# A change to a kernel

A Trainium2 kernel in Tile for eight cores. Each change is traced through the code before it is run; then its result is given, and at the end why.

## The inputs

From the reference program:

~~~python
kernel_name = 'mk_conv_preact_d2_conv_nchw64_ce596e'
_drawn_inputs = setup_float32
def setup_float32(seed: int = 0):
    np.random.seed(seed)
    _w = jnp.asarray
    def _rec_inputs():
        import jax
        import jax.numpy as jnp
        _gk = jax.random.key(0)
        x = 1.508e-05 + 1 * jax.random.normal(jax.random.fold_in(_gk, 1), (16, 64, 256, 256), jnp.float32)
        return x
    x = _rec_inputs()
    def _L0_conv_setup():
        import jax, jax.numpy as jnp
        import numpy as np
        from jax import lax
        EPS = 1e-08
        def _depthwise_sobel(x):
            c = x.shape[1]
            kx = jnp.array([[-1.0, 0.0, 1.0], [-2.0, 0.0, 2.0], [-1.0, 0.0, 1.0]], dtype=x.dtype)
            ky = jnp.array([[1.0, 2.0, 1.0], [0.0, 0.0, 0.0], [-1.0, -2.0, -1.0]], dtype=x.dtype)
            wx = jnp.tile(kx[None, None], (c, 1, 1, 1))
            wy = jnp.tile(ky[None, None], (c, 1, 1, 1))
            dn = lax.conv_dimension_numbers(x.shape, wx.shape, ('NCHW', 'OIHW', 'NCHW'))
            gx = lax.conv_general_dilated(x, wx, window_strides=(1, 1), padding='SAME', dimension_numbers=dn, feature_group_count=c)
            gy = lax.conv_general_dilated(x, wy, window_strides=(1, 1), padding='SAME', dimension_numbers=dn, feature_group_count=c)
            return jnp.sqrt(gx * gx + gy * gy + EPS)
        key = jax.random.key(0)
        x = jax.random.normal(key, (16, 64, 256, 256), dtype=jnp.float32)
        return {'x': x}
    _L0_conv_all = _L0_conv_setup()
    _L0_conv_in = {k: v for k, v in _L0_conv_all.items() if k in ()}
    del _L0_conv_all
    def _L1_conv_setup():
        import jax, jax.numpy as jnp
        import numpy as np
        NC = 64
        B, H, W = (32, 128, 128)
        key = jax.random.key(0)
        kx, = jax.random.split(key, 1)
        x = jax.random.normal(kx, (B, NC, H, W), dtype=jnp.float32)
        exp_param = jnp.eye(NC, dtype=jnp.float32)[:, :, None, None]
        bias = jnp.zeros((NC, 1, 1), dtype=jnp.float32)
        return {'x': x, 'exp_param': exp_param, 'bias': bias}
    _L1_conv_all = _L1_conv_setup()
    _L1_conv_in = {k: v for k, v in _L1_conv_all.items() if k in ('exp_param', 'bias', )}
    del _L1_conv_all
    return {
        "x": x,
        "L1_conv_exp_param": _L1_conv_in["exp_param"],
        "L1_conv_bias": _L1_conv_in["bias"],
    }
def setup_float32(seed=0):
    import zlib
    import numpy as np
    out = dict(_drawn_inputs(seed))
    spreads = {'L1_conv_bias': (0.0, 0.419)}
    factors = {}
    for name, (base, spread) in spreads.items():
        noise = np.random.default_rng([zlib.crc32(name.encode()), seed]).standard_normal(out[name].shape)
        drawn = base * np.exp(spread * noise) if base else spread * noise
        out[name] = jnp.asarray(drawn.astype(out[name].dtype))
    for name, factor in factors.items():
        out[name] = (out[name] * factor).astype(out[name].dtype)
    return out
def setup_inputs():
    return {k: jnp.asarray(v).astype(jnp.bfloat16) for k, v in setup_float32(0).items()}
~~~

## The kernel

This version passes the check below.

~~~python
import contextlib
import math
import numpy as np
import concourse.bass as bass
import concourse.tile as tile
from concourse import mybir
from concourse.libnrt import get_dma_mask_from_physical, logical_to_physical_core_id
BF = mybir.dt.bfloat16
F32 = mybir.dt.float32
AF = mybir.ActivationFunctionType
ALU = mybir.AluOpType
NB = 16
C = 64
W = 256
RPC = 32
HR = 16
WP = W + 2
NPX = HR * W
CH = 1024
NCH = NPX // CH
ND = 6
NG = 8
NP = 4
NX = 4
DEPTH = 3
CREDIT = 4.0
SLACK = 0.1
GROUPS = [list(range(8))]
def input_shard_spec():
    return {}
def _tables():
    ident = np.eye(128, dtype=np.float32)
    ch = np.arange(128) % C
    grp = (ch[:, None] // 2 == ch[None, :] // 2).astype(np.float32) / 32.0
    flags = np.ones((8, 128, 2), dtype=np.float32)
    flags[0, :64, 0] = 0.0
    flags[7, 64:, 1] = 0.0
    return ident, grp, flags
def _credit_signals():
    table = [()] * 128
    for base in range(0, 128, 8):
        zero = logical_to_physical_core_id(base, 0)
        to = []
        for q in range(1, 8):
            one = logical_to_physical_core_id(base + q, 0)
            mask = get_dma_mask_from_physical(zero, one)
            engines = [e for e in range(16) if mask >> e & 1]
            to.append((one, engines[q % len(engines)]))
        table[zero] = tuple(to)
    return tuple(table)
COST = dict(
    conv=("PE", 2.36, "p", None), square=("ACT", 0.92, "sq", "p"), add=("DVE", 0.34, None, "sq"),
    stats1=("DVE", 0.6, None, None), mag_ln=("ACT", 1.13, "ls", None), mag_exp=("ACT", 0.95, None, "ls"),
    x1=("DVE", 0.6, None, None), stats2=("DVE", 0.6, None, None), aggr1=("DVE", 0.12, None, None), pack1=("DVE", 0.13, None, None),
    aggr2=("DVE", 0.12, None, None), pack2=("DVE", 0.13, None, None), exch1=("POOL", 0.1, None, None), exch2=("POOL", 0.1, None, None),
    tot1=("PE", 0.15, "sm", None), sum1=("DVE", 0.1, None, "sm"), pads=("DVE", 0.13, None, None), cols=("DVE", 0.15, None, None),
    var1=("DVE", 0.13, None, None), fix0=("DVE", 0.26, None, None), fix17=("DVE", 0.26, None, None), edge=("DVE", 0.34, None, None),
    eps1=("DVE", 0.07, None, None), inv1=("DVE", 0.07, None, None),
    d=("POOL", 3.5, None, None), load=("POOL", 2.0, None, None), **{"pass": ("POOL", 0.4, None, None)}, tot2=("PE", 0.15, "sm", None),
    sum2=("DVE", 0.1, None, "sm"), var2=("DVE", 0.13, None, None), scales=("ACT", 0.55, None, None), shift=("DVE", 0.1, None, None),
    y=("DVE", 0.46, "y", None), bias=("DVE", 0.4, None, None), ln=("ACT", 1.04, None, None),
    mm=("PE", 0.53, "p", None), exp=("ACT", 0.93, None, "p"), o=("DVE", 0.6, None, "y"), send=("POOL", 0.4, None, None),
)
BUFS = dict(p=3, sq=3, ls=1, sm=2, y=2)
BIAS = {"aggr2": 5, "bias": -2, "var2": 5, "square": 25, "ln": 5, "shift": -20, "mag_ln": 0, "conv": -1, "o": -13, "x1": -17, "cols": -1, "pack2": 10, "exp": 7, "mag_exp": 4, "tot1": 20, "load": -17, "pack1": -14, "scales": -18, "eps1": 23, "var1": 2, "inv1": -6, "sum2": 24, "fix17": -16, "y": 21, "d": -6, "pads": 28, "add": 0, "exch1": 2, "aggr1": 0, "mm": 18, "exch2": 15, "fix0": 21, "stats1": -6, "sum1": -4, "edge": -15, "stats2": -10, "tot2": -6}
URGENT = {}
HOP = 0.13
GATHER = 7.0
EARLY = 3.0
FLIGHT = 6.5
STORE = 5.85
FINE, PAIRS, WIDE = {0: 2, 2: 2, 4: 2, 6: 1, 7: 1}, {0: 2, 2: 2, 4: 2, 6: 2}, {0: 4, 4: 2, 6: 2}
S_PARTS = [FINE, FINE] + [WIDE] * (NB - 3) + [FINE]
HALF, WHOLE = {0: 1, 1: 1, 2: 1, 3: 1}, {0: 2, 2: 2}
B_PARTS = [HALF] * 2 + [WHOLE] * (NB - 3) + [HALF]
def _x1_parts(i):
    parts = {}
    for k, n in S_PARTS[i].items():
        for a in range(k, k + n, 2):
            parts[a] = (k, min(2, k + n - a))
    return parts
def _cost(key):
    name, i = key[:2]
    cost = COST[name][1]
    if name in ("mag_ln", "mag_exp"):
        cost += 0.43 * (S_PARTS[i][key[2]] - 2)
    if name == "ln":
        cost += 0.86 * (B_PARTS[i][key[2]] - 1)
    if name == "x1" and _x1_parts(i)[key[2]][1] == 1:
        cost -= 0.27
    return cost
def _graph():
    deps = {}
    def op(key, *after):
        deps[key] = [one if isinstance(one[-1], float) else (one, HOP) for one in after if one]
    for k in range(2, 8):
        op(("stats1", 1, k))
    for i in range(NB):
        head = [("cols", i), ("edge", i)] if i else []
        for k in range(8):
            op(("conv", i, k), *head, ("d", i, k // 4) if i else None)
            op(("square", i, k), ("conv", i, k))
            op(("add", i, k), ("square", i, k))
            if i + 2 < NB:
                op(("stats1", i + 2, k), (("pass", i + 2), 4.0) if i + 2 >= NX else (("load", i + 2), 9.0) if i + 2 > 2 else None)
        for k, n in S_PARTS[i].items():
            op(("mag_ln", i, k), *(("add", i, a) for a in range(k, k + n)), ("inv1", i) if i else None)
            op(("mag_exp", i, k), ("mag_ln", i, k))
        for a, (k, n) in _x1_parts(i).items():
            op(("x1", i, a), ("mag_exp", i, k))
            for b in range(a, a + n):
                op(("stats2", i, b), ("x1", i, a))
        for q, n in B_PARTS[i].items():
            op(("ln", i, q), *(("y", i, p) for p in range(q, q + n)))
            for p in range(q, q + n):
                op(("mm", i, p), ("ln", i, q))
        for q in range(4):
            op(("y", i, q), ("shift", i), ("y", i, q - 1) if q % 2 else None)
            op(("bias", i, q), ("y", i, q), ("stats2", i, 2 * q), ("stats2", i, 2 * q + 1))
            op(("exp", i, q), ("mm", i, q))
            op(("o", i, q), ("exp", i, q), ("bias", i, q))
        op(("aggr2", i), *(("stats2", i, k) for k in range(8)))
        op(("pack2", i), ("aggr2", i))
        op(("exch2", i), ("pack2", i))
        op(("tot2", i), (("exch2", i), GATHER if i else EARLY))
        op(("sum2", i), ("tot2", i))
        op(("var2", i), ("sum2", i))
        op(("scales", i), ("var2", i))
        op(("shift", i), ("scales", i))
        if i:
            op(("aggr1", i), *(("stats1", i, k) for k in range(2 if i == 1 else 0, 8)))
            op(("pack1", i), ("aggr1", i))
            op(("exch1", i), ("pack1", i))
            op(("tot1", i), (("exch1", i), GATHER if i > 2 else EARLY))
            op(("sum1", i), ("tot1", i))
            op(("pads", i), ("sum1", i))
            op(("cols", i), ("sum1", i), ("aggr1", i))
            op(("fix0", i), ("pads", i))
            op(("fix17", i), ("pads", i))
            op(("edge", i), ("fix0", i), ("fix17", i), ("conv", i - 2, 7) if i > 1 else None)
            op(("var1", i), ("sum1", i))
            op(("eps1", i), ("var1", i))
            op(("inv1", i), ("eps1", i))
            for h in range(2):
                there = (("pass", i), 4.0) if i >= NX else (("load", i), 9.0) if i > 2 else None
                op(("d", i, h), there, ("conv", i - 2, 4 * h + 3) if i > 1 else None)
        if NX <= i + 3 < NB:
            op(("pass", i + 3), (("load", i + 3), 8.0))
        if i + 3 < NB:
            op(("load", i + 3), *((("x1", i - 1, a) for a in _x1_parts(i - 1)) if i else ()), ("conv", i - 1, 7) if i else None)
        for c in range(NCH):
            op(("send", i, c), ("o", i, c))
    return deps
def _order():
    deps = _graph()
    after = {key: [] for key in deps}
    for key, before in deps.items():
        for one, lag in before:
            after[one].append((key, lag))
    due = {}
    def latest(key):
        if key not in due:
            t = STORE * (NCH * key[1] + key[2]) if key[0] == "send" else 1e6
            for one, lag in after[key]:
                t = min(t, latest(one) - lag - _cost(key))
            due[key] = t
        return due[key]
    for key in sorted(deps, key=lambda one: -one[1]):
        latest(key)
    end, free = {}, dict.fromkeys(("PE", "ACT", "DVE", "POOL"), 0.0)
    taken = {name: [] for name in BUFS}
    holder, stored, order, gone, halves = {}, [], [], 0.0, {}
    gives = dict(square=("conv", "p"), add=("square", "sq"), mag_exp=("mag_ln", "ls"), sum1=("tot1", "sm"),
                 sum2=("tot2", "sm"), exp=("mm", "p"), o=("y", "y"))
    waiting = {key: len(before) for key, before in deps.items()}
    ready = {key for key, n in waiting.items() if n == 0}
    def start(key):
        name = key[0]
        engine, _, take, _ = COST[name]
        t = free[engine]
        for one, lag in deps[key]:
            t = max(t, end[one] + lag)
        if name == "y" and key[2] % 2:
            take = None
        if take is not None and len(taken[take]) >= BUFS[take]:
            back = taken[take][-BUFS[take]]
            if back is None:
                return None
            t = max(t, back + HOP)
        if name == "add" and key[2] == 0 and key[1] >= 4:
            n = NCH * (key[1] - 4) + NCH - 1
            if len(stored) <= n:
                return None
            t = max(t, stored[n] + 2.0)
        if name == "send":
            n = NCH * key[1] + key[2]
            if len(stored) < n:
                return None
            t = max(t, gone)
            if n >= ND:
                t = max(t, stored[n - ND] + CREDIT)
        return t
    while ready:
        options = [(t, key) for key in ready if (t := start(key)) is not None]
        first = {}
        for t, key in options:
            engine = COST[key[0]][0]
            first[engine] = min(first.get(engine, 1e9), t)
        engine = min(first, key=first.get)
        t, key = min(
            (one for one in options if COST[one[1][0]][0] == engine and one[0] <= first[engine] + SLACK),
            key=lambda one: (due[one[1]] - BIAS.get(one[1][0], 0.0) - URGENT.get(one[1][:2], 0.0), one[1]),
        )
        name = key[0]
        _, _, take, give = COST[name]
        cost = _cost(key)
        end[key] = free[engine] = t + cost
        if name == "send":
            gone = t + FLIGHT - 1.5
        if name in ("exch1", "exch2"):
            end[key] = max(end[key], gone)
        if name == "y" and key[2] % 2:
            take = None
        if name == "o":
            halves[key[1], key[2] // 2] = halves.get((key[1], key[2] // 2), 0) + 1
            give = give if halves[key[1], key[2] // 2] == 2 else None
        if take is not None:
            holder[key] = len(taken[take])
            taken[take].append(None)
        if give is not None:
            kind, buf = gives[name]
            key_of = (key[1], key[2] // 2 * 2) if name == "o" else key[1:]
            taken[buf][holder[(kind, *key_of)]] = end[key]
        if name == "send":
            stored.append(max(stored[-1] if stored else 0.0, t + FLIGHT) + STORE)
        order.append((t, len(order), key))
        ready.discard(key)
        for one, _ in after[key]:
            waiting[one] -= 1
            if waiting[one] == 0:
                ready.add(one)
    assert len(order) == len(deps)
    return [key for _, _, key in sorted(order)]
def kernel(tc: tile.TileContext, ins: dict, outs: list) -> None:
    nc = tc.nc
    x = ins["x"]
    out = outs[0]
    ident_np, grp_np, flags_np = _tables()
    signals = _credit_signals()
    ident_d = nc.inline_tensor(ident_np, name="ident_tab")
    grp_d = nc.inline_tensor(grp_np, name="grp_tab")
    flags_d = nc.inline_tensor(flags_np, name="flags_tab")
    with contextlib.ExitStack() as es:
        cp = es.enter_context(tc.sbuf_pool(name="const", bufs=1))
        wp = es.enter_context(tc.sbuf_pool(name="wp", bufs=3))
        yp = es.enter_context(tc.sbuf_pool(name="yp", bufs=2))
        x1p = es.enter_context(tc.sbuf_pool(name="x1p", bufs=4))
        sp = es.enter_context(tc.sbuf_pool(name="small", bufs=3))
        lp = es.enter_context(tc.sbuf_pool(name="land", bufs=1))
        pp = es.enter_context(tc.psum_pool(name="pp", bufs=3))
        ps = es.enter_context(tc.psum_pool(name="ps", bufs=2))
        xbs = [lp.tile([128, HR + 2, WP], BF, name="xt%d" % k) for k in range(NX)]
        stage = lp.tile([128, HR + 2, WP], BF, name="stage")
        lands = [lp.tile([128, 7, CH], BF, name="land%d" % k) for k in range(ND)]
        sts = [lp.tile([128, 2], F32, name="st%d" % k) for k in range(NG)]
        gaths = [lp.tile([128, 8, 2], F32, name="gath%d" % k) for k in range(NG)]
        shared = [t[:] for t in (*lands, *gaths, *xbs)]
        nsems = 2 * NB + 2 * NX + 2 * ND + NG + NP
        cc = es.enter_context(tc.collective(replica_groups=GROUPS, shared_outs=shared, sems=nsems))
        es.enter_context(tc.manual_schedule())
        xsems, xcreds, lsems = cc.sems[:NX], cc.sems[NX : 2 * NX], cc.sems[2 * NX : 2 * NX + ND]
        ssems = cc.sems[2 * NX + ND : 2 * NX + ND + NG]
        psems = cc.sems[2 * NX + ND + NG : 2 * NX + ND + NG + NP]
        csems = cc.sems[2 * NX + ND + NG + NP : 2 * NX + 2 * ND + NG + NP]
        sems = iter(cc.sems[2 * NX + 2 * ND + NG + NP :])
        xts = {}
        def load(i, behind=None):
            xt = xbs[i % NX]
            cut = (0, 8, 17) if i == 0 else (0, 17)
            for arm in tc.SwitchCoreId([mybir.EngineType.SP], n=128):
                lo = RPC * (arm.logical % 8)
                dmas = []
                for a, b in zip(cut, cut[1:]):
                    dmas.append(nc.sync.dma_start(out=xt[0:64, 1 + a : 1 + b, 1:257], in_=x[i, :, lo + a : lo + b, :]))
                    c = min(b, 16)
                    dmas.append(nc.sync.dma_start(out=xt[64:128, 1 + a : 1 + c, 1:257], in_=x[i, :, lo + 16 + a : lo + 16 + c, :]))
                for p, row, at in ((0, 0, lo - 1), (64, 0, lo + 15), (64, 17, lo + RPC)):
                    at %= 256
                    dmas.append(nc.sync.dma_start(out=xt[p : p + 64, row : row + 1, 1:257], in_=x[i, :, at : at + 1, :]))
                if behind is not None:
                    tc.add_manual_dep(
                        dmas[0].ins, behind.ins.name,
                        mybir.DependencyInfo(mybir.DependencyClass.Sync, mybir.DependencyReason.DATA),
                        reason="the exchange goes first",
                    )
            xts[i] = xt
        def load_static(dst, i, r):
            lo, hi = RPC * r, RPC * r + RPC
            a = 1 if r == 0 else 0
            nc.gpsimd.dma_start(out=dst[0:64, a:18, 1:257], in_=x[i, :, lo - 1 + a : lo + 17, :])
            b = 17 if r == 7 else 18
            nc.gpsimd.dma_start(out=dst[64:128, 0:b, 1:257], in_=x[i, :, lo + 15 : lo + 15 + b, :])
        def load_late(i):
            xt = xbs[i % NX]
            for arm in tc.SwitchCoreId([mybir.EngineType.Pool], n=128):
                r = arm.logical % 8
                base = arm.logical - r
                one = logical_to_physical_core_id(base + 1, arm.node_id_4)
                if r == 0:
                    cc.remote_sem_update(
                        xcreds[i % NX], pid=one % 8, routing_id=arm.pa.rid,
                        dma_engine_mask=get_dma_mask_from_physical(arm.pa.phys, one), release=[xt[:]],
                    )
                    continue
                load_static(xt, i, r)
                if r == 1:
                    load_static(stage, i, 0)
            xts[i] = xt
        def pass_on(i):
            xt = xbs[i % NX]
            xsem, xcred = xsems[i % NX], xcreds[i % NX]
            for arm in tc.SwitchCoreId([mybir.EngineType.Pool], n=128):
                r = arm.logical % 8
                base = arm.logical - r
                one = logical_to_physical_core_id(base + 1, arm.node_id_4)
                zero = logical_to_physical_core_id(base, arm.node_id_4)
                if r == 0:
                    cc.wait_inc(xsem, bin(get_dma_mask_from_physical(one, zero)).count("1"), acquire=[xt[:]])
                elif r == 1:
                    cc.wait_inc(xcred, bin(get_dma_mask_from_physical(zero, one)).count("1"), block_collective=True)
                    cc.remote_dma(
                        xt[:], stage[:], remote_sem=xsem, pid=zero % 8, routing_id=arm.pa.rid,
                        dma_engine_mask=get_dma_mask_from_physical(arm.pa.phys, zero),
                    )
        idf = cp.tile([128, 128], F32, name="idf")
        grp = cp.tile([128, 128], F32, name="grp")
        fl = cp.tile([128, 2], F32, name="fl")
        ebd = cp.tile([128, 128], BF, name="ebd")
        bias_b = cp.tile([128, 1], BF, name="bias_b")
        bias = cp.tile([128, 1], F32, name="bias")
        nfl = cp.tile([128, 2], F32, name="nfl")
        zer = cp.tile([128, HR + 2, 2], BF, name="zer")
        eps8 = cp.tile([128, 1], F32, name="eps8")
        eps5 = cp.tile([128, 1], F32, name="eps5")
        lnt = cp.tile([128, 1], F32, name="lnt")
        warm = cp.tile([128, 512], BF, name="warm")
        wt = {v: cp.tile([128, 128], BF, name="w%d" % int(v + 2)) for v in (1.0, 2.0, -1.0, -2.0)}
        dts = [cp.tile([128, HR, WP], BF, name="d%d" % k) for k in range(2)]
        nc.scalar.dma_start(out=idf[:], in_=ident_d[:, :])
        load(0)
        nc.scalar.dma_start(out=grp[:], in_=grp_d[:, :])
        pid = nc.sync.partition_id()
        nc.sync.dma_start(out=fl[:], in_=flags_d[bass.ds(pid, 1), :, :].rearrange("a p f -> (a p) f"))
        nc.vector.memset(warm[:], 0.0)
        nc.vector.memset(ebd[:], 0.0)
        e2 = ins["L1_conv_exp_param"].rearrange("i j a b -> i (j a b)")
        bi = ins["L1_conv_bias"].rearrange("c a b -> c (a b)")
        for h in range(2):
            nc.scalar.dma_start(out=bias_b[h * 64 : h * 64 + 64, :], in_=bi)
            nc.scalar.dma_start(out=ebd[h * 64 : h * 64 + 64, h * 64 : h * 64 + 64], in_=e2)
        nc.vector.memset(zer[:], 0.0)
        nc.vector.memset(stage[:, 0, :], 0.0)
        nc.vector.memset(stage[:, :, 0:258:257], 0.0)
        nc.vector.memset(eps8[:], 1e-8)
        nc.vector.memset(eps5[:], 1e-5)
        nc.vector.memset(lnt[:], math.log(0.1))
        for k in range(2):
            nc.vector.memset(dts[k][:, :, 0:258:257], 0.0)
        for v in wt:
            nc.vector.tensor_scalar(out=wt[v][:], in0=idf[:], scalar1=v, scalar2=None, op0=ALU.mult)
        nex, open_ex, idx1, idx2 = [0], [], {}, {}
        def aggr(bn, n=8):
            st = sts[nex[0] % NG]
            nc.vector.bn_aggr(out=st[:], in_=bn[:, 0:n])
            nex[0] += 1
            return nex[0] - 1
        def pack(n):
            st = sts[n % NG]
            return nc.vector.scalar_tensor_tensor(
                out=st[:, 1:2], in0=st[:, 0:1], scalar=st[:, 0:1], in1=st[:, 1:2], op0=ALU.mult, op1=ALU.add
            )
        def exchange(n):
            open_ex.append(n)
            if len(open_ex) > 2:
                sent(open_ex.pop(0))
            st, gath = sts[n % NG], gaths[n % NG]
            sem = next(sems)
            inc = cc.remote_dma_broadcast_einops(
                gath[:], st[:], remote_sem=sem, repeat="R p f -> S p R f", local_sem=ssems[n % NG]
            )
            cc.wait_inc(sem, inc, acquire=[gath[:]])
            return gath
        def sent(n):
            cc.wait_inc(
                ssems[n % NG], nc.gpsimd.remote_dma_broadcast_local_sem_inc,
                acquire_for_writing=[sts[n % NG][:]], block_collective=True,
            )
        def totals(gath):
            tot = ps.tile([128, 8, 2], F32, name="sm", tag="sm")
            nc.tensor.matmul(tot[:], grp[:], gath[:], start=True, stop=True)
            return tot
        def sums(tot, sc):
            nc.vector.tensor_reduce(
                out=sc[:, 0:2], in_=tot[:].rearrange("p r f -> p f r"), axis=mybir.AxisListType.X, op=ALU.add
            )
        def minus_var(sc):
            nc.vector.scalar_tensor_tensor(
                out=sc[:, 2:3], in0=sc[:, 0:1], scalar=sc[:, 0:1], in1=sc[:, 1:2], op0=ALU.mult, op1=ALU.subtract
            )
        ps_of, sqs, bn1s, bn2s, g1, g2, scs, x1s, sc2s, lss, t1s, t2s = {}, {}, {}, {}, {}, {}, {}, {}, {}, {}, {}, {}
        def stats1(i, k):
            if k == 0:
                bn1s[i] = sp.tile([128, 8, 6], F32, name="bn1")
            nc.vector.bn_stats(out=bn1s[i][:, k, :], in_=xts[i][:, 1 + 2 * k : 3 + 2 * k, 1:257])
        def d_main(i, eng, r0=1, r1=15):
            xt, d = xts[i], dts[i % 2]
            eng.tensor_tensor(out=d[:, r0:r1, 1:257], in0=xt[:, r0:r1, 1:257], in1=xt[:, r0 + 2 : r1 + 2, 1:257], op=ALU.subtract)
        def tot1(i):
            t1s[i] = totals(g1.pop(i))
        def sum1(i):
            scs[i] = sp.tile([128, 8], F32, name="sc1")
            sums(t1s.pop(i), scs[i])
        def pads(i):
            nc.vector.tensor_scalar(out=scs[i][:, 5:7], in0=nfl[:], scalar1=scs[i][:, 0:1], scalar2=None, op0=ALU.mult)
        def cols(i):
            nc.vector.tensor_scalar(out=xts[i][:, :, 0:258:257], in0=zer[:], scalar1=scs[i][:, 0:1], scalar2=None, op0=ALU.add)
        def var1(i):
            minus_var(scs[i])
        def fix0(i):
            row = xts[i][:, 0, 1:257]
            nc.vector.tensor_scalar(out=row, in0=row, scalar1=fl[:, 0:1], scalar2=scs[i][:, 5:6], op0=ALU.mult, op1=ALU.add)
        def fix17(i):
            row = xts[i][:, 17, 1:257]
            nc.vector.tensor_scalar(out=row, in0=row, scalar1=fl[:, 1:2], scalar2=scs[i][:, 6:7], op0=ALU.mult, op1=ALU.add)
        def edge(i):
            xt, d = xts[i], dts[i % 2]
            nc.vector.tensor_tensor(out=d[:, 0:16:15, 1:257], in0=xt[:, 0:16:15, 1:257], in1=xt[:, 2:18:15, 1:257], op=ALU.subtract)
        def eps1(i):
            sc = scs[i]
            nc.vector.tensor_scalar(out=sc[:, 3:4], in0=sc[:, 2:3], scalar1=-1.0, scalar2=1e-5, op0=ALU.mult, op1=ALU.add)
        def inv1(i):
            nc.vector.reciprocal(out=scs[i][:, 4:5], in_=scs[i][:, 3:4])
        def conv(i, k):
            xt, d = xts[i], dts[i % 2]
            p = pp.tile([128, 1024], F32, name="p", tag="p")
            r = 2 * k
            gx, gy = p[:, 0:512], p[:, 512:1024]
            taps = [
                (gx, 1.0, xt[:, r : r + 2, 2:258], True, False),
                (gx, 1.0, xt[:, r + 2 : r + 4, 2:258], False, False),
                (gy, 1.0, d[:, r : r + 2, 0:256], True, False),
                (gy, 1.0, d[:, r : r + 2, 2:258], False, False),
                (gy, 2.0, d[:, r : r + 2, 1:257], False, True),
                (gx, 2.0, xt[:, r + 1 : r + 3, 2:258], False, False),
                (gx, -1.0, xt[:, r : r + 2, 0:256], False, False),
                (gx, -1.0, xt[:, r + 2 : r + 4, 0:256], False, False),
                (gx, -2.0, xt[:, r + 1 : r + 3, 0:256], False, True),
            ]
            for o, w, src, st, sp_ in taps:
                nc.tensor.matmul(o, wt[w][:], src, start=st, stop=sp_)
            ps_of[i, k] = p
        def square(i, k):
            sq = wp.tile([128, 1024], BF, name="sq")
            nc.scalar.activation(out=sq[:], in_=ps_of.pop((i, k))[:], func=AF.Square)
            sqs[i, k] = sq
        def add(i, k):
            sq = sqs.pop((i, k))
            if k == 0:
                x1s[i] = x1p.tile([128, NPX], BF, name="x1")
                bn2s[i] = sp.tile([128, 8, 6], F32, name="bn2")
            nc.vector.tensor_tensor(out=x1s[i][:, k * 512 : k * 512 + 512], in0=sq[:, 0:512], in1=sq[:, 512:1024], op=ALU.add)
        def mag_ln(i, k):
            a, n = k * 512, S_PARTS[i][k] * 512
            ls = wp.tile([128, 2048], F32, name="ls", bufs=1)
            nc.scalar.activation(out=ls[:, 0:n], in_=x1s[i][:, a : a + n], func=AF.Ln, scale=scs[i][:, 4:5], bias=eps8[:])
            lss[i, k] = ls
        def mag_exp(i, k):
            a, n = k * 512, S_PARTS[i][k] * 512
            nc.scalar.activation(out=x1s[i][:, a : a + n], in_=lss.pop((i, k))[:, 0:n], func=AF.Exp, scale=0.5)
        def x1_add(i, k):
            n = _x1_parts(i)[k][1]
            s3 = x1s[i][:, k * 512 : (k + n) * 512].rearrange("p (r w) -> p r w", w=W)
            nc.vector.tensor_tensor(out=s3, in0=s3, in1=xts[i][:, 1 + 2 * k : 1 + 2 * (k + n), 1:257], op=ALU.add)
        def stats2(i, k):
            nc.vector.bn_stats(out=bn2s[i][:, k, :], in_=x1s[i][:, k * 512 : k * 512 + 512])
        def aggr1(i, n=8):
            idx1[i] = aggr(bn1s.pop(i), n)
        def pack1(i):
            return pack(idx1[i])
        def exch1(i):
            g1[i] = exchange(idx1[i])
        def aggr2(i):
            idx2[i] = aggr(bn2s.pop(i))
        def pack2(i):
            pack(idx2[i])
        def exch2(i):
            g2[i] = exchange(idx2[i])
        def tot2(i):
            t2s[i] = totals(g2.pop(i))
        def sum2(i):
            sc2s[i] = sp.tile([128, 8], F32, name="sc2")
            sums(t2s.pop(i), sc2s[i])
        def var2(i):
            minus_var(sc2s[i])
        def back_scales(i):
            sc = sc2s[i]
            nc.scalar.activation(out=sc[:, 4:5], in_=sc[:, 2:3], func=AF.Ln, scale=-1.0, bias=eps5[:])
            nc.scalar.activation(out=sc[:, 7:8], in_=sc[:, 4:5], func=AF.Exp, scale=0.5, bias=lnt[:])
            nc.scalar.activation(out=sc[:, 6:7], in_=sc[:, 4:5], func=AF.Exp, scale=-0.5)
        def back_shift(i):
            sc = sc2s[i]
            nc.vector.tensor_tensor(out=sc[:, 1:2], in0=sc[:, 7:8], in1=sc[:, 0:1], op=ALU.subtract)
        ys = {}
        def y_of(i, q, n=1):
            return ys[i, q // 2][:, q % 2 * 1024 : (q % 2 + n) * 1024]
        def back_y(i, q):
            sc = sc2s[i]
            if q % 2 == 0:
                ys[i, q // 2] = yp.tile([128, 2048], BF, name="y")
            x1c = x1s[i][:, q * 1024 : q * 1024 + 1024]
            nc.vector.tensor_scalar(out=y_of(i, q), in0=x1c, scalar1=sc[:, 1:2], scalar2=sc[:, 7:8], op0=ALU.add, op1=ALU.max)
        def back_bias(i, q):
            x1c = x1s[i][:, q * 1024 : q * 1024 + 1024]
            nc.vector.tensor_scalar(out=x1c, in0=x1c, scalar1=bias[:], scalar2=None, op0=ALU.add)
        def back_ln(i, q):
            y = y_of(i, q, B_PARTS[i][q])
            nc.scalar.activation(out=y, in_=y, func=AF.Ln, scale=sc2s[i][:, 6:7])
        def back_mm(i, q):
            y = y_of(i, q)
            p = pp.tile([128, 1024], F32, name="p", tag="p")
            for a in (0, 512):
                nc.tensor.matmul(p[:, a : a + 512], ebd[:], y[:, a : a + 512], start=True, stop=True)
            ps_of[i, q, "b"] = p
        def back_exp(i, q):
            nc.scalar.activation(out=y_of(i, q), in_=ps_of.pop((i, q, "b"))[:], func=AF.Exp)
        def back_o(i, q):
            x1c = x1s[i][:, q * 1024 : q * 1024 + 1024]
            nc.vector.tensor_tensor(out=x1c, in0=y_of(i, q), in1=x1c, op=ALU.add)
        out_v = out.rearrange("b c (R q r) w -> b q c R (r w)", R=8, q=2 * NCH)
        done = {}
        sources = []
        def send(i, c):
            n = i * NCH + c
            o = x1s[i][:, c * CH : c * CH + CH]
            land, sem, credit = lands[n % ND], lsems[n % ND], csems[n % ND]
            if n >= ND:
                cc.remote_sem_update_broadcast(credit, signals=signals, release=[land[:]])
            sources.append(o)
            for arm in tc.SwitchCoreId([mybir.EngineType.Pool, mybir.EngineType.SP], n=128):
                r = arm.logical % 8
                base = arm.logical - r
                if n >= ND:
                    cc.wait_inc(credit, 1, block_collective=True)
                if r:
                    tgt = logical_to_physical_core_id(base, arm.node_id_4)
                    mask = get_dma_mask_from_physical(arm.pa.phys, tgt)
                    inc = bin(mask).count("1")
                    def left(m):
                        cc.wait_inc(psems[m % NP], inc, acquire_for_writing=[sources[m]], block_collective=True)
                    if n:
                        left(n - 1)
                    cc.remote_dma(
                        land[:, r - 1], o, remote_sem=sem, pid=tgt % 8, routing_id=arm.pa.rid, dma_engine_mask=mask,
                        local_sem=psems[n % NP],
                    )
                    if n == NB * NCH - 1:
                        left(n)
                    continue
                me = arm.pa.phys
                inc = 0
                for q in range(1, 8):
                    src = logical_to_physical_core_id(base + q, arm.node_id_4)
                    inc += bin(get_dma_mask_from_physical(src, me)).count("1")
                cc.wait_inc(sem, inc, acquire=[land[:]])
                stores = []
                for h in range(2):
                    p0, at = h * 64, h * NCH + c
                    stores.append(nc.sync.dma_start(out=out_v[i, at, :, 0], in_=o[p0 : p0 + 64, :]))
                    stores.append(nc.sync.dma_start(out=out_v[i, at, :, 1:8], in_=land[p0 : p0 + 64]))
                for one in stores:
                    mine = done.setdefault(base, [])
                    if len(mine) >= DEPTH:
                        tc.add_manual_dep(
                            one.ins, mine[-DEPTH].ins.name,
                            mybir.DependencyInfo(mybir.DependencyClass.Sync, mybir.DependencyReason.DATA),
                            reason="few stores queued",
                        )
                    mine.append(one)
        nc.scalar.preload_act_table_set("natural_log_exp_and_others")
        load(1)
        def keep_warm(n, src):
            p = pp.tile([128, 1024], F32, name="p", tag="p")
            for _ in range(n):
                nc.tensor.matmul(p[:, 0:512], warm[:, 0:128], src, start=True, stop=True)
        keep_warm(15, warm[:])
        d_main(0, nc.gpsimd, 1, 9)
        for k in range(6):
            stats1(0, k)
        acc = cp.tile([128, 2], F32, name="acc")
        for m, (fn, scale) in enumerate(((AF.Identity, 1.0 / NPX), (AF.Square, NPX ** -0.5))):
            sq = wp.tile([128, 1024], BF, name="sq")
            nc.scalar.activation(
                out=sq[:].rearrange("p (r w) -> p r w", w=W), in_=xts[0][:, 13:17, 1:257], func=fn, scale=scale, accum_out=acc[:, m : m + 1]
            )
        aggr1(0, 6)
        pack1(0)
        st = sts[idx1[0]]
        packed = nc.vector.scalar_tensor_tensor(out=st[:], in0=st[:], scalar=0.75, in1=acc[:], op0=ALU.mult, op1=ALU.add)
        exch1(0)
        keep_warm(16, xts[0][:, 9:11, 1:257])
        d_main(0, nc.vector, 9, 15)
        nc.vector.tensor_scalar(out=nfl[:], in0=fl[:], scalar1=-1.0, scalar2=1.0, op0=ALU.mult, op1=ALU.add)
        nc.vector.tensor_copy(out=bias[:], in_=bias_b[:])
        load(2, packed)
        stats1(1, 0)
        stats1(1, 1)
        tot1(0)
        keep_warm(7, xts[0][:, 9:11, 1:257])
        for fn in (sum1, pads, cols, fix0, fix17, var1, edge, eps1, inv1):
            fn(0)
        def late(i):
            (load if i < NX else load_late)(i)
        def d_pool(i, h):
            d_main(i, nc.gpsimd, *((1, 8), (8, 15))[h])
        steps = dict(
            conv=conv, square=square, add=add, stats1=stats1, mag_ln=mag_ln, mag_exp=mag_exp, x1=x1_add, stats2=stats2,
            aggr1=aggr1, pack1=pack1, exch1=exch1, aggr2=aggr2, pack2=pack2, exch2=exch2, tot1=tot1, sum1=sum1, pads=pads, cols=cols,
            var1=var1, fix0=fix0, fix17=fix17, edge=edge, eps1=eps1, inv1=inv1, d=d_pool, load=late, tot2=tot2, sum2=sum2, var2=var2,
            scales=back_scales, shift=back_shift, y=back_y, bias=back_bias, ln=back_ln, mm=back_mm, exp=back_exp, o=back_o,
            send=send, **{"pass": pass_on},
        )
        for name, *args in _order():
            steps[name](*args)
        for n in open_ex:
            sent(n)
~~~

## The check

Each version is built for the chip and then run in the instruction-level simulator with its race detector on. The run must end, and the outputs must be finite and agree with the reference within bounds. A version can fail by a data race, a semaphore race, a deadlock, NaN or inf, wrong values, a read of memory that it has not written, or a refusal by the build. The simulator fills memory that was never written with NaN and refuses most reads of bytes that still belong to an earlier tile. Tile gives a tile its slot at its first write; tiles of one tag take their slots in the order in which the code first writes them, while other ready work may be reordered; a deadlock over slots is found when the kernel is built.

## Change 1, to the kernel above

~~~diff
--- before.py
+++ after.py
@@ -64,6 +64,7 @@
 BUFS = dict(p=3, sq=3, ls=1, sm=2, y=2)
 BIAS = {"aggr2": 5, "bias": -2, "var2": 5, "square": 25, "ln": 5, "shift": -20, "mag_ln": 0, "conv": -1, "o": -13, "x1": -17, "cols": -1, "pack2": 10, "exp": 7, "mag_exp": 4, "tot1": 20, "load": -17, "pack1": -14, "scales": -18, "eps1": 23, "var1": 2, "inv1": -6, "sum2": 24, "fix17": -16, "y": 21, "d": -6, "pads": 28, "add": 0, "exch1": 2, "aggr1": 0, "mm": 18, "exch2": 15, "fix0": 21, "stats1": -6, "sum1": -4, "edge": -15, "stats2": -10, "tot2": -6}
 URGENT = {}
+THERE = {1: 2.5, 2: 6.0}
 HOP = 0.13
 GATHER = 7.0
 EARLY = 3.0
@@ -93,7 +94,7 @@
     deps = {}
     def op(key, *after):
         deps[key] = [one if isinstance(one[-1], float) else (one, HOP) for one in after if one]
-    for k in range(2, 8):
+    for k in range(8):
         op(("stats1", 1, k))
     for i in range(NB):
         head = [("cols", i), ("edge", i)] if i else []
@@ -128,7 +129,7 @@
         op(("scales", i), ("var2", i))
         op(("shift", i), ("scales", i))
         if i:
-            op(("aggr1", i), *(("stats1", i, k) for k in range(2 if i == 1 else 0, 8)))
+            op(("aggr1", i), *(("stats1", i, k) for k in range(8)))
             op(("pack1", i), ("aggr1", i))
             op(("exch1", i), ("pack1", i))
             op(("tot1", i), (("exch1", i), GATHER if i > 2 else EARLY))
@@ -182,6 +183,8 @@
             t = max(t, end[one] + lag)
         if name == "y" and key[2] % 2:
             take = None
+        if name in ("stats1", "d") and key[1] < 3:
+            t = max(t, THERE[key[1]])
         if take is not None and len(taken[take]) >= BUFS[take]:
             back = taken[take][-BUFS[take]]
             if back is None:
@@ -275,7 +278,7 @@
         sems = iter(cc.sems[2 * NX + 2 * ND + NG + NP :])
         xts = {}
         def load(i, behind=None):
-            xt = xbs[i % NX]
+            xt = xbs[i % NX] if i else stage
             cut = (0, 8, 17) if i == 0 else (0, 17)
             for arm in tc.SwitchCoreId([mybir.EngineType.SP], n=128):
                 lo = RPC * (arm.logical % 8)
@@ -346,21 +349,17 @@
         warm = cp.tile([128, 512], BF, name="warm")
         wt = {v: cp.tile([128, 128], BF, name="w%d" % int(v + 2)) for v in (1.0, 2.0, -1.0, -2.0)}
         dts = [cp.tile([128, HR, WP], BF, name="d%d" % k) for k in range(2)]
+        load(0)
         nc.scalar.dma_start(out=idf[:], in_=ident_d[:, :])
-        load(0)
         nc.scalar.dma_start(out=grp[:], in_=grp_d[:, :])
+        nc.scalar.preload_act_table_set("natural_log_exp_and_others")
         pid = nc.sync.partition_id()
         nc.sync.dma_start(out=fl[:], in_=flags_d[bass.ds(pid, 1), :, :].rearrange("a p f -> (a p) f"))
         nc.vector.memset(warm[:], 0.0)
         nc.vector.memset(ebd[:], 0.0)
         e2 = ins["L1_conv_exp_param"].rearrange("i j a b -> i (j a b)")
         bi = ins["L1_conv_bias"].rearrange("c a b -> c (a b)")
-        for h in range(2):
-            nc.scalar.dma_start(out=bias_b[h * 64 : h * 64 + 64, :], in_=bi)
-            nc.scalar.dma_start(out=ebd[h * 64 : h * 64 + 64, h * 64 : h * 64 + 64], in_=e2)
         nc.vector.memset(zer[:], 0.0)
-        nc.vector.memset(stage[:, 0, :], 0.0)
-        nc.vector.memset(stage[:, :, 0:258:257], 0.0)
         nc.vector.memset(eps8[:], 1e-8)
         nc.vector.memset(eps5[:], 1e-5)
         nc.vector.memset(lnt[:], math.log(0.1))
@@ -586,8 +585,9 @@
                             reason="few stores queued",
                         )
                     mine.append(one)
-        nc.scalar.preload_act_table_set("natural_log_exp_and_others")
-        load(1)
+        for h in range(2):
+            nc.sync.dma_start(out=bias_b[h * 64 : h * 64 + 64, :], in_=bi)
+            nc.sync.dma_start(out=ebd[h * 64 : h * 64 + 64, h * 64 : h * 64 + 64], in_=e2)
         def keep_warm(n, src):
             p = pp.tile([128, 1024], F32, name="p", tag="p")
             for _ in range(n):
@@ -609,15 +609,15 @@
         exch1(0)
         keep_warm(16, xts[0][:, 9:11, 1:257])
         d_main(0, nc.vector, 9, 15)
+        nc.vector.memset(xbs[0][:, 17, :], 0.0)
         nc.vector.tensor_scalar(out=nfl[:], in0=fl[:], scalar1=-1.0, scalar2=1.0, op0=ALU.mult, op1=ALU.add)
-        nc.vector.tensor_copy(out=bias[:], in_=bias_b[:])
-        load(2, packed)
-        stats1(1, 0)
-        stats1(1, 1)
+        load(1, packed)
+        load(2)
         tot1(0)
         keep_warm(7, xts[0][:, 9:11, 1:257])
         for fn in (sum1, pads, cols, fix0, fix17, var1, edge, eps1, inv1):
             fn(0)
+        nc.vector.tensor_copy(out=bias[:], in_=bias_b[:])
         def late(i):
             (load if i < NX else load_late)(i)
         def d_pool(i, h):
~~~

### Trace

1. Hunks in order.
 - `THERE = {1: 2.5, 2: 6.0}`: a new table for the host-side order model.
 - `for k in range(8)` for `stats1` of image 1, and `aggr1` waiting on all eight. Touches `bn1s[1]`.
 - `start`: `stats1` and `d` of images below 3 get a floor on their time.
 - `load`: image 0 goes to `stage`, not `xbs[0]`.
 - `load(0)` moves ahead of the `idf` DMA; the table preload moves up; the two memsets of `stage` go; the bias and `ebd` DMAs leave this place.
 - The bias and `ebd` DMAs return on `nc.sync` where the preload and `load(1)` stood.
 - A memset of `xbs[0][:, 17, :]`; `load(1, packed)` and `load(2)`; `stats1(1, 0)` and `(1, 1)` go; the copy into `bias` moves after the image 0 setup.

2. The order model. Could `THERE[key[1]]` meet key 0? `stats1` enters the graph as image 1 and as `i + 2`, so from 1 up. `d` is made only under `if i:`. Only 1 and 2 are looked up. The floor raises `t`, is finite and never returns `None`, so the loop still makes progress and `len(order) == len(deps)` can hold.

3. `bn1s[1]` used to be created by the explicit `stats1(1, 0)`. Is k = 0 now issued first? `if k == 0: bn1s[i] = sp.tile(...)` would otherwise raise a KeyError. All eight keys have no predecessor, the same floor 2.5, the same cost 0.6 and one successor `aggr1(1)`, so `due` is equal. The selection breaks the tie by `one[1]`, the key tuple, so k = 0 is taken, then 1, up to 7. The final sort is by `t`, which grows on one engine. Image 2 has the same shape with floor 6.0. `aggr1(1)` reads `bn[:, 0:8]`, all written by those eight ops. No hole is left by the removed calls.

4. Slots. `bn1` has three buffers: images 0, 1, 2 fit, and image 3 needs `aggr1(0, 6)`, which is in the prologue. `sc1` has three: `sum1(3)` needs the last `mag_ln(0)`. Could the new order place `sum1(3)` before an `add(0, k)` on DVE and block it? In the model `load(3)` costs 2.0, its data comes 9.0 later, eight `stats1` at 0.6 follow, then `GATHER` 7.0: about 23 at the earliest. Image 0 has the nearest due times and its eight convolutions take about 19. The two added stats ops take 1.2 of DVE time. Nothing here turns the order, though the full order cannot be run by hand. The tags `p`, `sq`, `ls`, `sm` and `y` are counted in `BUFS`.

5. `stage` as image 0. Which bytes does `load(0)` write? With `cut = (0, 8, 17)`, partitions 0–63 get rows 1–8 and 9–17; partitions 64–127 get rows 1–8 and 9–16. The three single-row DMAs fill row 0 of both halves and row 17 of the upper half, with `at %= 256` keeping the address inside x. All 18 rows hold finite data in columns 1–256. Columns 0 and 257 have no writer until `cols(0)`, which writes `xts[0][:, :, 0:258:257]` in full. Before it, `d_main`, `stats1`, the accumulating activations and `keep_warm` read only `1:257`. `conv(0, k)` reads the side columns, after the `cols(0)` call.

6. The removed memsets of `stage` protected the later whole-tile send `xt[:], stage[:]` from core 1. Is some byte now unwritten there? `load_static(stage, i, 0)` starts the lower half at row 1, so row 0 of partitions 0–63 is left. It holds image 0's row 31 on core 1, after `fix0(0)` with flag 1, hence finite. The columns hold image 0's mean. At core 0 `cols(i)` replaces the columns and `fix0` multiplies row 0 of the lower half by `flags[0, :64, 0] = 0.0` and adds the mean. A stale finite value times zero is zero, so the result is right. `stats1` reads rows 1–16 only and `d_pool` rows 1–16 only, so the stale row never enters before `fix0`.

7. Is `stage` refilled on core 1 while image 0 still uses it? The first refill is `load_late(4)`. In the graph `load(4)` comes with i = 1 and waits for every `x1(0, a)` and for `conv(0, 7)`. Those are the last readers of `xts[0]`. They come first in program order, and Tile's access tracking puts a wait between them and the Pool DMAs, whose target is the same tile. Images 5 to 15 refill and send as before.

8. `xbs[0]` now first carries image 4. On core 0 `remote_sem_update(..., release=[xt[:]])` follows the only earlier access, the new memset, and core 1 sends after the credit; all 18 × 258 elements arrive. On cores 1–6 `load_static` writes all rows in columns 1–256, and `cols(4)` the rest. On core 7 `b = 17`, so row 17 of partitions 64–127 is left out. `fix17` multiplies it by 0, and NaN would survive that. The new `nc.vector.memset(xbs[0][:, 17, :], 0.0)` writes exactly this row over 128 partitions. `xbs[1]`, `xbs[2]` and `xbs[3]` get row 17 from `load(1..3)`, whose wrapped row is finite.

9. `xbs[0]` is in `shared` and `stage` is not. Remote writes target `xt[:]`, `land` and `gath`; `stage` is only a source, as before. Credits of `xcreds[0]` and `xsems[0]` keep their one use for each of images 4, 8 and 12.

10. `load(1, packed)` on SP. Can it form a cycle? `packed` needs `stats1(0, 0..5)`, the two activations and `aggr1(0, 6)`, all fed by `load(0)`, which is ahead on SP. The bias and `ebd` DMAs ahead of it on SP need only the `ebd` memset on DVE, which comes early. `load(2)` stands behind `load(1)` on SP. Nothing before `packed` reads image 1. Both loads precede the first `stats1` or `d` of images 1 and 2 in program order, so `xts[1]` and `xts[2]` exist.

11. Constants. `idf` still precedes the `wt` scaling. `ebd` is zeroed and then gets two diagonal blocks by plain bf16 DMAs, legal from SP, before `back_mm`. `bias_b` is filled by SP before the copy to `bias`, which precedes `_order()` and so every `back_bias`. `nfl` is still written before `pads(0)`. The preload only moves earlier, with the same set name, ahead of all activations.

12. Weighing. No certain fault was found. The riskiest new access is core 1's whole-tile read of `stage` without its zeroing, closed by `load(0)` writing all rows, by `cols(0)`, and by `fix0` with flag 0 at core 0. Next is core 7's row 17 of `xbs[0]`, closed by the added memset. What remains is a slot deadlock from the changed order, which step 4 makes unlikely. The forecast is a pass.

Verdict before the run: it passes the check (chance of passing: 88 in 100).

### Result

The version passed the check.

## Why change 1 passed

A near version read memory that it had not written, or went out of bounds:

~~~text
concourse.bass_interp.WorkerFailure: Worker process crashed during simulation: 8 (exit code 1)
Worker 8 raised RuntimeError: Attempt to read data for sbuf tensor xt0_118 (id: 6) accessed memory that's partially uninitialized
~~~

From that version to this one:

~~~diff
--- before.py
+++ after.py
@@ -65,4 +65,5 @@
 BIAS = {"aggr2": 5, "bias": -2, "var2": 5, "square": 25, "ln": 5, "shift": -20, "mag_ln": 0, "conv": -1, "o": -13, "x1": -17, "cols": -1, "pack2": 10, "exp": 7, "mag_exp": 4, "tot1": 20, "load": -17, "pack1": -14, "scales": -18, "eps1": 23, "var1": 2, "inv1": -6, "sum2": 24, "fix17": -16, "y": 21, "d": -6, "pads": 28, "add": 0, "exch1": 2, "aggr1": 0, "mm": 18, "exch2": 15, "fix0": 21, "stats1": -6, "sum1": -4, "edge": -15, "stats2": -10, "tot2": -6}
 URGENT = {}
+THERE = {1: 2.5, 2: 6.0}
 HOP = 0.13
 GATHER = 7.0
@@ -94,5 +95,5 @@
     def op(key, *after):
         deps[key] = [one if isinstance(one[-1], float) else (one, HOP) for one in after if one]
-    for k in range(2, 8):
+    for k in range(8):
         op(("stats1", 1, k))
     for i in range(NB):
@@ -129,5 +130,5 @@
         op(("shift", i), ("scales", i))
         if i:
-            op(("aggr1", i), *(("stats1", i, k) for k in range(2 if i == 1 else 0, 8)))
+            op(("aggr1", i), *(("stats1", i, k) for k in range(8)))
             op(("pack1", i), ("aggr1", i))
             op(("exch1", i), ("pack1", i))
@@ -183,4 +184,6 @@
         if name == "y" and key[2] % 2:
             take = None
+        if name in ("stats1", "d") and key[1] < 3:
+            t = max(t, THERE[key[1]])
         if take is not None and len(taken[take]) >= BUFS[take]:
             back = taken[take][-BUFS[take]]
@@ -583,5 +586,4 @@
                         )
                     mine.append(one)
-        load(1)
         for h in range(2):
             nc.sync.dma_start(out=bias_b[h * 64 : h * 64 + 64, :], in_=bi)
@@ -608,13 +610,13 @@
         keep_warm(16, xts[0][:, 9:11, 1:257])
         d_main(0, nc.vector, 9, 15)
+        nc.vector.memset(xbs[0][:, 17, :], 0.0)
         nc.vector.tensor_scalar(out=nfl[:], in0=fl[:], scalar1=-1.0, scalar2=1.0, op0=ALU.mult, op1=ALU.add)
-        nc.vector.tensor_copy(out=bias[:], in_=bias_b[:])
-        load(2, packed)
-        stats1(1, 0)
-        stats1(1, 1)
+        load(1, packed)
+        load(2)
         tot1(0)
         keep_warm(7, xts[0][:, 9:11, 1:257])
         for fn in (sum1, pads, cols, fix0, fix17, var1, edge, eps1, inv1):
             fn(0)
+        nc.vector.tensor_copy(out=bias[:], in_=bias_b[:])
         def late(i):
             (load if i < NX else load_late)(i)
~~~

Image 0 now lands in `stage`, so `xbs[0]` carries its first image at i = 4. On core 7, `load_static(xt, 4, 7)` takes `b = 17` and leaves row 17 of partitions 64–127 unwritten. `cols(4)` fills only columns 0 and 257 of it, and `fix17` then reads columns 1–256 of that row before scaling them by the zero flag. In the kernel before the change `load(0)` had filled that row of `xbs[0]` through its wrapped single-row DMA.

Here `nc.vector.memset(xbs[0][:, 17, :], 0.0)` writes it. The near version lacks that line, and its worker 8 stopped with a read of `xt0` that was "partially uninitialized". The message names the tile, not the instruction. By the code only the core with r = 7 leaves bytes of `xbs[0]` unwritten that are read later, and `fix17(4)` is the first to read them: `stats1` and `d_pool` stop at row 16, and `edge` and `conv` come after it. No other hunk between the two versions writes `xbs[0]`.

The deciding rule is the checker's: memory never written is NaN, and most reads of it are refused, `fix17`'s among them, even where the value is multiplied by 0.

The mirror gap, row 0 of the lower half on core 0, is closed otherwise: core 1 sends the whole of `stage`. The removed `stage` memsets are replaced by `load(0)` for rows 0–17 and by `cols(0)` for the two side columns, so that send reads only written, finite bytes.

On a chip. No chip run of this version is shown, and a pass in the simulator leaves that open.

The trace in hindsight. The forecast was right, and step 8 decided it: it named core 7, `b = 17`, partitions 64–127 and the memset, which is the gap behind the near version's message. Step 6 closed the other new access, the send of `stage` without its zeroing.

In step 6 the row number holds too: on core 1 lo is 32, so row 0 of the lower half is image 0's row lo - 1 = 31.

Step 4 rested on a guess about the final order, with the list not run by hand; the result settles that no slot deadlock occurs.

To carry over. When a buffer's first user moves to another buffer, list for each core the rows that its later partial loads skip, and find who writes them first; a later multiplication by 0 does not excuse the read.
